# A change to a kernel

A Trainium2 kernel in raw Bass. Each change is traced through the code before it is run; then its result is given, and at the end why.

## The inputs

From the reference program:

~~~python
kernel_name = 'mk_prb_d1_jaxref_r8_cf0fcd'
_drawn_inputs = setup_inputs
def setup_inputs(seed: int=0):
    np.random.seed(seed)
    _w = jnp.asarray
    def _L0_attn_setup():
        import jax, jax.numpy as jnp
        import numpy as np
        N_HEAD = 16
        NEG_INF = jnp.finfo(jnp.float32).min
        key = jax.random.key(seed)
        k1, k2, k3, k4 = jax.random.split(key, 4)
        B, T, C = (4, 256, 128)
        x = jax.random.normal(k1, (B, T, C), dtype=jnp.float32)
        w_attn = jax.random.normal(k2, (C, 3 * C), dtype=jnp.float32) * C ** (-0.5)
        w_proj = jax.random.normal(k3, (C, C), dtype=jnp.float32) * C ** (-0.5)
        decay_raw = jax.random.normal(k4, (N_HEAD,), dtype=jnp.float32)
        return {'x': x, 'w_attn': w_attn, 'w_proj': w_proj, 'decay_raw': decay_raw}
    _L0_attn_in = _L0_attn_setup()
    def _L0_ffn_setup():
        import jax, jax.numpy as jnp
        import numpy as np
        B, T, D = (2, 256, 128)
        E, DFF, TOPK = (8, 512, 2)
        TEMPERATURE = 1.0
        key = jax.random.key(seed)
        k_x, k_w1, k_w2, k_r = jax.random.split(key, 4)
        x = jax.random.normal(k_x, (B, T, D), dtype=jnp.float32)
        W1 = jax.random.normal(k_w1, (E, DFF, D), dtype=jnp.float32) * 0.02
        W2 = jax.random.normal(k_w2, (E, D, DFF), dtype=jnp.float32) * 0.02
        Wr = jax.random.normal(k_r, (E, D), dtype=jnp.float32) * 0.02
        return {'x': x, 'W1': W1, 'W2': W2, 'Wr': Wr}
    _L0_ffn_in = _L0_ffn_setup()
    _d = {'L0_attn_x': _L0_attn_in['x'], 'L0_attn_w_attn': _L0_attn_in['w_attn'], 'L0_attn_w_proj': _L0_attn_in['w_proj'], 'L0_attn_decay_raw': _L0_attn_in['decay_raw'], 'L0_ffn_W1': _L0_ffn_in['W1'], 'L0_ffn_W2': _L0_ffn_in['W2'], 'L0_ffn_Wr': _L0_ffn_in['Wr']}
    _x0 = _d['L0_attn_x']
    _d['L0_attn_x'] = jax.random.normal(jax.random.fold_in(jax.random.key(seed), 1), (8, 512, 128), dtype=_x0.dtype)
    del _x0
    return _d
def setup_inputs(seed=0):
    import zlib
    import numpy as np
    out = dict(_drawn_inputs(seed))
    spreads = {}
    factors = {}
    for name, (base, spread) in spreads.items():
        noise = np.random.default_rng([zlib.crc32(name.encode()), seed]).standard_normal(out[name].shape)
        drawn = base * np.exp(spread * noise) if base else spread * noise
        out[name] = jnp.asarray(drawn.astype(out[name].dtype))
    for name, factor in factors.items():
        out[name] = (out[name] * factor).astype(out[name].dtype)
    return out
~~~

## The kernel

This version passes the check below. Parts that the changes do not touch are left out, as marked.

~~~python
from contextlib import ExitStack
import concourse.bass as bass
from concourse import mybir
F32 = mybir.dt.float32
F32R = mybir.dt.float32r
I32 = mybir.dt.int32
U32 = mybir.dt.uint32
BF16 = mybir.dt.bfloat16
ALU = mybir.AluOpType
ACT = mybir.ActivationFunctionType
AX = mybir.AxisListType
P = 128
BATCH, SEQ, C = 8, 512, 128
HEADS = 16
HD = C // HEADS
QUADS = 4
QROWS = P // QUADS
GROUPS = HEADS // QUADS
NGROUP = BATCH * GROUPS
TILES = SEQ // P
NTILE = BATCH * TILES
EXPERTS, DFF = 8, 512
FT = DFF // P
EPS = 1e-5
SCALE = float(HD) ** -0.5
NEG = -3.0e38
KINDS = 6
HEAD_ROWS = KINDS * HD
STRIP = 2 * QROWS
UNITS = 10
P1_TILES = (((0, 3),), ((0, 2), (384, 0)), ((0, 1), (256, 1)), ((0, 3),), ((0, 2), (384, 0)))
DVE_BATCHES, POOL_BATCHES = (0, 1, 3, 4, 6, 7), (2, 5)
ROUTE = {2: {0: ("R1",), 1: ("R2",), 3: ("R3",)},
         3: {0: ("R4",), 1: ("R5",), 3: ("R6",)},
         4: {0: ("R7", "GX"), 1: ("CT",), 3: ("R8",)},
         5: {0: ("R9",), 3: ("R10",)},
         6: {0: ("R11",), 3: ("R12",)},
         7: {0: ("R13",), 3: ("R14",)},
         8: {0: ("R15",)},
         11: {0: ("R16",)},
         12: {0: ("R17",)}}
FIRST_SEND_SLOT = 8
ALL_UNITS = UNITS * NGROUP
TOPK = 2
EARLY = {0: (("VL", 12), ("LN", 4), ("LN", 5)),
         1: (("NX", 16), ("VS", 12), ("LC", 4), ("LN", 6), ("LN", 7), ("CZ", 1)),
         2: (("XB", 16), ("XS", 16), ("NX", 20), ("LC", 8), ("LN", 8), ("LN", 9)),
         3: (("VL", 16), ("XB", 20), ("XS", 20), ("VS", 16), ("NX", 24), ("LC", 12), ("LN", 10), ("LN", 11), ("CZ", 2)),
         4: (("VL", 20), ("XB", 24), ("XS", 24), ("VS", 20), ("NX", 28), ("LC", 16), ("LN", 12), ("LN", 13))}
EARLY_1 = (("VL", 24), ("XB", 28), ("XS", 28), ("VS", 24), ("LC", 20), ("LN", 14), ("LN", 15), ("CZ", 3), ("VL", 28),
           ("VS", 28), ("LC", 24), ("LC", 28))
SENDS = 3
SECOND_PICK_SLOT = FIRST_SEND_SLOT + -(-NTILE // SENDS)
SLOTS = (BATCH * SEQ * TOPK + EXPERTS * (P - 1)) // P
RING = 8
ROWS_LAG = 2
ROW = C + 2
TOKEN_ROW = 1 + ROW
NOWHERE = 1 << 20
WIDE = C + EXPERTS
POOL_NORMS = (1, 2, 3)
NORM_PARTS = (slice(0, TILES), slice(TILES, 4 * TILES), slice(4 * TILES, NTILE))
VCOL = HD + 1
VROW = HEADS * VCOL + QROWS - VCOL + 1
ACT_UNITS = 2
FILLS = 8
PICKS_STEP, GAP_STEP = 12, 13
TWO23 = 8388608.0
LAST_SLOT = NGROUP + 5
def score_place(tile, quad):
    pair, strip = quad // 2, quad % 2
    i = {3: 3 * pair, 2: 3 * pair + 1, 0: 3 * pair + 1, 1: 2}[tile]
    return 2 * i + strip, {3: 0, 2: 0, 0: 384, 1: pair * 256}[tile]
def probs_place(tile, quad):
    pair, strip = quad // 2, quad % 2
    if tile == 2:
        return 5 * pair + 4, strip * 256
    return 5 * pair + strip + (0 if tile == 0 else 2), 384 if tile == 3 else 0
def slot_steps(n):
    steps = []
    def step(kind, index, limit, *more):
        if 0 <= index < limit:
            steps.append((kind, index - n, *more))
    def per_batch(kind, phase):
        if (n - phase) % GROUPS == 0:
            b = (n - phase) // GROUPS
            if 0 <= b < BATCH and b >= {"XT": 2, "V": 1}.get(kind, 0 if kind in ("YT", "PJ") else 1):
                steps.append((kind, b * GROUPS - n))
    def route(i):
        for kind in ROUTE.get(n, {}).get(i, ()):
            steps.append((kind, 0))
    def p1(i):
        step("P1", n, NGROUP, i)
        route(i)
        if n == 0:
            steps.extend(EARLY.get(i, ()))
        if n == 1 and i == 0:
            steps.extend((kind, c - n) for kind, c in EARLY_1)
    if n == NGROUP + 1:
        steps.append(("MI", 0))
    step("KD", n + 1, NGROUP)
    step("QD", n + 1, NGROUP)
    p1(0)
    step("TE", n - 1, NGROUP, 0, 2)
    per_batch("KA", -3)
    per_batch("QA", -2)
    per_batch("VR", -2)
    per_batch("V", -1)
    per_batch("YT", 8)
    step("SA", n, NGROUP)
    step("PV", n - 2, NGROUP, 0)
    p1(1)
    per_batch("KR", -3)
    per_batch("QR", -2)
    step("TE", n - 1, NGROUP, 2, 4)
    step("PV", n - 2, NGROUP, 1)
    per_batch("KM", -3)
    per_batch("QM", -2)
    if n == NGROUP + 4:
        steps += [("MD", 0, 1), ("MU", 0, 2)]
    per_batch("PJ", 8)
    if n == NGROUP + 4:
        for s in range(2, SLOTS):
            steps.append(("MD", 0, s))
            if s + 2 < SLOTS:
                steps.append(("MU", 0, s + 1))
    if n == SECOND_PICK_SLOT:
        steps.append(("SR", 0))
    pick = int(n > SECOND_PICK_SLOT)
    first = SENDS * (n - (SECOND_PICK_SLOT + 1 if pick else FIRST_SEND_SLOT))
    if 0 <= first < NTILE:
        steps.append(("SC", 0, pick, first, min(NTILE, first + SENDS)))
    if n < FILLS:
        steps.append(("FL", 0, n))
    p1(2)
    step("TE", n - 1, NGROUP, 4, 6)
    step("PV", n - 2, NGROUP, 2)
    per_batch("KL", -3)
    per_batch("QL", -2)
    p1(3)
    step("TE", n - 1, NGROUP, 6, 8)
    step("PV", n - 2, NGROUP, 3)
    per_batch("KW", -3)
    per_batch("QW", -2)
    per_batch("XT", -4)
    p1(4)
    step("TE", n - 1, NGROUP, 8, 10)
    if n == NGROUP + 2:
        steps.append(("MU", 0, 0))
    step("NT", n - 3, NGROUP)
    if n == NGROUP + 2:
        steps += [("MD", 0, 0), ("MU", 0, 1)]
    if n in (NGROUP - 2, NGROUP - 1, NGROUP):
        steps.append(("WL", 0, n - (NGROUP - 2)))
    return steps
PROLOGUE = [
    ("BN", 0, 0, 0, 4), ("RS", 0, 0), ("NX", 0), ("WU", 18), ("XB", 0), ("KA", 0), ("QA", 0), ("WU", 16),
    ("BN", 0, 1, 4, 16), ("RS", 0, 1), ("NP", 4), ("NP", 8), ("NP", 12),
    ("KR", 0), ("QR", 0), ("KM", 0), ("QM", 0), ("LN", 0), ("LN", 1),
    ("KL", 0), ("QL", 0), ("KW", 0, 0), ("QW", 0, 0), ("KD", 0), ("QD", 0), ("KW", 0, 1), ("QW", 0, 1),
    ("VL", 0), ("XB", 4), ("LN", 2), ("LN", 3), ("CZ", 0),
    ("BN", 0, 2, 16, 20), ("BN", 0, 2, 20, 24), ("VL", 4), ("XB", 8), ("XS", 8),
    ("BN", 0, 2, 24, 28), ("VL", 8), ("XB", 12), ("XS", 12), ("BN", 0, 2, 28, 32), ("RS", 0, 2),
    ("V0", 0), ("VS", 4), ("VS", 8), ("LC", 0)]
MISC_KINDS = ("KA", "QA", "VL", "NT", "YT", "PJ", "CT")
def misc_uses():
    uses = {}
    for kind, d, *_ in PROLOGUE:
        if kind in MISC_KINDS:
            uses[kind, d] = len(uses)
    for n in range(LAST_SLOT):
        for kind, d, *_ in slot_steps(n):
            if kind in MISC_KINDS:
                uses[kind, n + d] = len(uses)
    return uses
MISC = misc_uses()
class At:
    def __init__(self, c):
        self.c = c
    def groups(self, per, more=0):
        return per * self.c + more
    def batches(self, per, more=0):
        return per * (self.c // GROUPS) + more
    def misc(self, kind, more=0):
        return MISC[kind, self.c] + more
    def misc_before(self, kind, groups, more=0):
        return MISC[kind, self.c - groups] + more
    @property
    def g(self):
        return self.c % GROUPS
    def ring(self, size):
        return self.c % size
    @property
    def parity(self):
        return self.c // GROUPS % 2
def run_prologue(steps):
    for kind, d, *more in PROLOGUE:
        if kind in steps:
            steps[kind](At(d), *more)
def run_slots(steps):
    for n in range(LAST_SLOT):
        for kind, d, *more in slot_steps(n):
            if kind in steps:
                steps[kind](At(n + d), *more)
def build(nc, x_in, w_attn, w_proj, decay_raw, w1t, w2t, wrt, out):
    with ExitStack() as ctx:
        def sb(name, shape, dt=F32):
            return ctx.enter_context(nc.sbuf_tensor(name, shape, dt))
        def sem(name):
            return ctx.enter_context(nc.semaphore(name))
        xt_dram = nc.dram_tensor("xt_dram", (BATCH - 2, P, SEQ), F32).ap()
        v_dram = nc.dram_tensor("v_dram", (BATCH - 1, P, TILES * WIDE), F32).ap()
        rows_dram = nc.dram_tensor("rows_dram", (SLOTS * P, ROW), F32).ap()
        k_dram, q_dram = (nc.dram_tensor(name, (2, HEADS * HEAD_ROWS, SEQ), BF16).ap() for name in ("k_dram", "q_dram"))
        picked_dram = nc.dram_tensor("picked_dram", (BATCH * SEQ * TOPK, C), F32).ap()
        ps1 = ctx.enter_context(nc.psum_tensor("ps1", [P, 4, 512], F32))
        psT = ctx.enter_context(nc.psum_tensor("psT", [P, 2, 512], F32))
        psO = ctx.enter_context(nc.psum_tensor("psO", [P, 512], F32))
        psM = ctx.enter_context(nc.psum_tensor("psM", [P, 512], F32))
        ident = sb("ident", [P, P])
        minus_half = sb("minus_half", [P, NTILE])
        w_qkv = sb("w_qkv", [P, 3 * C + EXPERTS])
        w_q = sb("w_q", [P, C])
        wo = sb("wo", [P, C])
        decay = sb("decay", [P, HEADS])
        decay_in = sb("decay_in", [P, HEADS])
        dec_neg = sb("dec_neg", [P, HEADS])
        dec_abs = sb("dec_abs", [P, HEADS])
        dec_exp = sb("dec_exp", [P, HEADS])
        dec_log = sb("dec_log", [P, HEADS])
        wdist = sb("wdist", [P, HEADS, SEQ])
        w2 = wdist[:, HEADS // 2:, :].rearrange("p h s -> p (h s)")
        slot_w1 = [wdist[:, j, :] for j in range(RING)]
        assert RING <= HEADS // 2
        x_all = sb("x_all", [P, NTILE, C])
        xn_all = sb("xn_all", [P, NTILE, TOKEN_ROW])
        mean = sb("mean", [P, NTILE])
        between = sb("between", [P, NTILE])
        var_eps = sb("var_eps", [P, NTILE])
        rstd = sb("rstd", [P, NTILE])
        xt = sb("xt", [P, 2, SEQ])
        values = sb("values", [P, 2, TILES, VROW])
        value_cols = values[:, :, :, 0:HEADS * VCOL].rearrange("p a t (h d) -> p a t h d", d=VCOL)
        v_back = sb("v_back", [P, TILES, WIDE])
        y = sb("y", [P, 2, TILES, C])
        yt = sb("yt", [P, SEQ])
        k_parts, q_parts = (sb(name, [P, 3, SEQ], BF16) for name in ("k_parts", "q_parts"))
        k_rows, q_rows = (sb(name, [P, 4, 2, SEQ], BF16) for name in ("k_rows", "q_rows"))
        row_max = sb("row_max", [P, 2, TILES, QUADS])
        scores = sb("scores", [P, 2, UNITS, SEQ])
        probs = sb("probs", [P, 2, UNITS, SEQ])
        early_part = probs[:, 1].rearrange("p u k -> p (u k)")
        dist, log_dist = early_part[:, 0:SEQ], early_part[:, SEQ:2 * SEQ]
        xt_early = early_part[:, 2 * SEQ:BATCH * SEQ].rearrange("p (b s) -> p b s", s=SEQ)
        stats = early_part[:, BATCH * SEQ:BATCH * SEQ + NTILE * 6].rearrange("p (t k) -> p t k", k=6)
        ones, before = (sb(name, [P, P], BF16) for name in ("ones", "before"))
        logits = sb("logits", [P, NTILE * EXPERTS])
        masked, pick1, pick2, places_f = (
            sb(name, [P, NTILE, EXPERTS]) for name in ("masked", "pick1", "pick2", "places_f"))
        picks = sb("picks", [P, NTILE, EXPERTS], BF16)
        counts = sb("counts", [P, NTILE + 1, EXPERTS])
        picked = probs[:].rearrange("p a u k -> p (a u k)")[:, 0:NTILE * TOPK * C].rearrange(
            "p (t k c) -> p t k c", k=TOPK, c=C)
        hidden_t = scores[:, 0, 0:2, :]
        slot_xt = scores[:, 0, 2, 0:2 * P].rearrange("p (r c) -> p r c", c=P)
        slot_y = [scores[:, 0, 3 + j // TILES, j % TILES * C:(j % TILES + 1) * C] for j in range(RING)]
        row_ring = sb("row_ring", [P, RING, ROW])
        slot_rows = [row_ring[:, j, :] for j in range(RING)]
        row_words = row_ring[:].rearrange("p r k -> p (r k)")
        past = row_words[:, 0:SLOTS * EXPERTS].rearrange("p (s e) -> p s e", e=EXPERTS)
        first_free = SLOTS * EXPERTS
        slot_no, slot_expert = (row_words[:, first_free + k * SLOTS:first_free + (k + 1) * SLOTS] for k in range(2))
        first_free += 2 * SLOTS
        top1, top2, best, gap_exp, place = (row_words[:, first_free + k * NTILE:first_free + (k + 1) * NTILE]
                                            for k in range(5))
        first_free += 5 * NTILE
        empty_row = row_words[:, first_free:first_free + ROW]
        assert first_free + ROW <= RING * ROW
        o_rows = sb("o_rows", [P, 2, SEQ])
        rden = sb("rden", [P, TILES, QUADS])
        rank = sb("rank", [P, EXPERTS])
        gate1 = sb("gate1", [P, NTILE])
        gate2 = sb("gate2", [P, NTILE])
        n_slots = sb("n_slots", [P, EXPERTS])
        ends_a = sb("ends_a", [P, EXPERTS])
        ends_b = sb("ends_b", [P, EXPERTS])
        places = sb("places", [P, TOPK, NTILE], I32)
        row_ids = sb("row_ids", [P, TOPK, NTILE], I32)
        expert_at = sb("expert_at", [P, SLOTS], I32)
        consts_dma = sem("consts_dma")
        first_x_loaded = sem("first_x_loaded")
        x_loaded = [sem(f"x_loaded{n}") for n in range(2)]
        decay_loaded = sem("decay_loaded")
        xt_full = sem("xt_full")
        xt_copied = sem("xt_copied")
        vo_free = sem("vo_free")
        v_stored = [sem(f"v_stored{k}") for k in range(3)]
        v_loaded = sem("v_loaded")
        values_ready = sem("values_ready")
        k_first = sem("k_first")
        q_first = sem("q_first")
        logits_ready = sem("logits_ready")
        w_loaded = sem("w_loaded")
        less_act = sem("less_act")
        pool_consts = sem("pool_consts")
        w_q_ready = sem("w_q_ready")
        decay_ready = sem("decay_ready")
        wdist_ready = sem("wdist_ready")
        wdist_causal = sem("wdist_causal")
        stats_ready = sem("stats_ready")
        var_ready = sem("var_ready")
        rstd_ready = sem("rstd_ready")
        xn_ready = sem("xn_ready")
        xn_pool = sem("xn_pool")
        misc_full = sem("misc_full")
        misc_free = sem("misc_free")
        hi_ready = sem("hi_ready")
        rest_ready = sem("rest_ready")
        mid_ready = sem("mid_ready")
        k_written = sem("k_written")
        q_written = sem("q_written")
        k_loaded = [sem(f"k_loaded{g}") for g in range(GROUPS)]
        q_loaded = [sem(f"q_loaded{g}") for g in range(GROUPS)]
        p1_full = sem("p1_full")
        p1_free = sem("p1_free")
        less_max = sem("less_max")
        turned = sem("turned")
        exp_ready = sem("exp_ready")
        pv_full = sem("pv_full")
        o_ready = sem("o_ready")
        den_ready = sem("den_ready")
        xt_stored = sem("xt_stored")
# ... lines 333 to 339 left out
        rows_sent = sem("rows_sent")
# ... lines 341 to 357 left out
        def xt_start(b):
            return xt[:, b, :] if b < 2 else xt_early[:, b - 2, :]
        def v_stage(b):
            flat = (probs[:, 0].rearrange("p u k -> p (u k)")[:, b * TILES * WIDE:(b + 1) * TILES * WIDE] if b < 6 else
                    o_rows[:].rearrange("p r k -> p (r k)")[:, 0:TILES * WIDE] if b == 6 else
                    y[:].rearrange("p r t c -> p (r t c)")[:, 0:TILES * WIDE])
            return flat.rearrange("p (t k) -> p t k", k=WIDE)
        def wait_staged(eng, b):
            eng.wait_ge(vo_free, b + 1)
            eng.wait_ge(misc_free, MISC["VL", b * GROUPS] + 1)
        def wait_v_stored(eng, last):
            eng.wait_ge(v_stored[0], 16 * 5)
            if last:
                eng.wait_ge(v_stored[1], 16)
                eng.wait_ge(v_stored[2], 16)
        def xt_bank(b):
            return psM[:] if b == 0 else psT[:, b % 2]
        def parts_bank(kind, at):
            return ps1[:, 2] if kind == "QA" and at.c == 0 else psM[:]
        half, w2_rows = EXPERTS * DFF // 2, w2t.rearrange("e (f p) c -> p (e f) c", p=P)
        w2_parts = (
            (w2[:, :half].rearrange("p (f c) -> p f c", c=C), w2_rows[:, :EXPERTS * FT // 2]),
            (w2[:, half:].rearrange("p (f c) -> p f c", c=C), w2_rows[:, EXPERTS * FT // 2:]))
        def add_picked(engine, eng, batches, summed):
            for n, b in enumerate(batches):
                x = x_all[:, b * TILES:(b + 1) * TILES, :]
                eng.wait_ge(picked_loaded[b], 16)
                for k in range(TOPK):
                    engine.tensor_tensor(x, x, picked[:, b * TILES:(b + 1) * TILES, k, :], ALU.add
                                         ).then_inc(summed, 1)
                    eng.wait_ge(summed, TOPK * n + k + 1)
        def part_rows(dst, at, some):
            return dst[at.parity].rearrange("(r k) s -> r k s", k=KINDS)[some]
        def head_rows(at, first):
            if at.c > 0:
                return slice(0, P)
            return slice(0, QROWS) if first == 0 else slice(QROWS, P)
        with nc.Block() as block:
            @block.sync
            def _(sp):
                def x_rows(b):
                    return x_in[b].rearrange("(t p) c -> p t c", p=P)
# ... lines 400 to 402 left out
                sp.dma_start(w_qkv[:, 0:3 * C], w_attn).then_inc(w_loaded, 16)
                for n, (first, end) in enumerate(((1, 4), (4, BATCH))):
                    sp.dma_start(x_all[:, first * TILES:end * TILES, :],
                                 x_in[first:end].rearrange("b (t p) c -> p (b t) c", p=P)).then_inc(x_loaded[n], 16)
                    if n == 0:
                        sp.dma_start(w_qkv[:, 3 * C:], wrt).then_inc(consts_dma, 16)
                sp.dma_start(wo[:], w_proj).then_inc(consts_dma, 16)
                def fill_step(at, n):
                    if n == 0:
                        sp.wait_ge(slot_table, 2)
                    first, end = n * SLOTS // FILLS, (n + 1) * SLOTS // FILLS
                    sp.dma_start(rows_dram[first * P:end * P].rearrange("(s p) c -> p s c", p=P),
                                 empty_row.rearrange("p (s c) -> p s c", s=1).broadcast_to([P, end - first, ROW])
                                 ).then_inc(filled, 16)
                def xt_store(at):
                    b = at.c // GROUPS
                    sp.wait_ge(xt_copied, b + 1)
                    sp.dma_start(xt_dram[b - 2], xt_early[:, b - 2, :]).then_inc(xt_stored, 16)
                def values_store(at):
                    b = at.c // GROUPS
                    wait_staged(sp, b)
                    sp.dma_start(v_dram[b - 1], v_stage(b).rearrange("p t k -> p (t k)")
                                 ).then_inc(v_stored[max(0, b - 5)], 16)
                def values_load(at):
                    if at.c == GROUPS:
                        wait_v_stored(sp, True)
                    else:
                        sp.wait_ge(values_ready, at.batches(1))
                    sp.dma_start(v_back[:].rearrange("p t k -> p (t k)"),
                                 v_dram[bass.ds(at.batches(1, -1), 1)].rearrange("b p s -> p (b s)")
                                 ).then_inc(v_loaded, 16)
                def keys_write(at, part=1):
                    sp.wait_ge(misc_free, at.misc("KA", 1))
                    some = head_rows(at, part)
                    rows = part_rows(k_dram, at, some)
                    for first, n in ((0, 3), (3, 2), (5, 1)):
                        sp.dma_start(rows[:, first:first + n], k_parts[some, 0:n]
                                     ).then_inc(k_written if part else k_first, 16)
                def queries_write(at, part=1):
                    sp.wait_ge(misc_free, at.misc("QA", 1))
                    some = head_rows(at, part)
                    rows = part_rows(q_dram, at, some)
                    for part_no, (first, n) in enumerate(((0, 3), (3, 2), (5, 1))):
                        sp.dma_start(rows[:, first:first + n],
                                     q_parts[some, part_no:part_no + 1].broadcast_to([some.stop - some.start, n, SEQ])
                                     ).then_inc(q_written if part else q_first, 16)
                def rows_load(dst, src, at, loaded):
                    heads = src[at.parity].rearrange("(g a b r) s -> g b r a s", g=GROUPS, a=2, b=2)
                    for strip in range(2):
                        sp.dma_start(dst[strip * STRIP:strip * STRIP + HEAD_ROWS, at.ring(4)], heads[at.g, strip]
                                     ).then_inc(loaded[at.g], 16)
                def keys_load(at):
                    if at.c >= 4:
                        sp.wait_ge(p1_full, at.groups(UNITS, -3 * UNITS))
                    if at.c == 0:
                        sp.wait_ge(k_first, 48)
                    elif at.g == 0 or at.c == 1:
                        sp.wait_ge(k_written, at.batches(48, 48))
                    rows_load(k_rows, k_dram, at, k_loaded)
                def queries_load(at):
                    if at.c == 0:
                        sp.wait_ge(q_first, 48)
                    elif at.g == 0 or at.c == 1:
                        sp.wait_ge(q_written, at.batches(48, 48))
                    rows_load(q_rows, q_dram, at, q_loaded)
                def xt_step(at):
                    sp.wait_ge(xt_stored, 16 * (BATCH - 2))
                    sp.wait_ge(misc_free, at.misc_before("QA", GROUPS, 1))
                    sp.dma_start(xt[:, at.parity, :],
                                 xt_dram[bass.ds(at.batches(1, -2), 1)].rearrange("b p s -> p (b s)")
                                 ).then_inc(xt_loaded, 16)
# ... lines 474 to 476 left out
                def load_w1(s):
                    start = sp.value_load(expert_at[0:1, bass.ds(s, 1)], min_val=0, max_val=(EXPERTS - 1) * DFF)
                    sp.dma_start(slot_w1[s % RING], w1t[:, bass.ds(start, DFF)]).then_inc(w1_loaded[s % RING], 16)
                def load_rows(s):
                    sp.dma_start(slot_rows[s % RING], rows_dram[s * P:(s + 1) * P, :]
                                 ).then_inc(rows_loaded[s % RING], 16)
                def expert_loads(at, part):
                    sp.wait_ge(p1_free, ALL_UNITS - (2 - part) * UNITS)
                    if part == 0:
                        sp.wait_ge(slot_table, 6)
                        for s in range(RING):
                            load_w1(s)
                    else:
                        sp.dma_start(*w2_parts[part - 1]).then_inc(w2_dma, 16)
                def first_rows(at):
                    sp.wait_ge(rows_sent, 16 * TOPK * NTILE)
                    for s in range(RING):
                        load_rows(s)
                def next_loads(at, s):
                    if s + RING < SLOTS:
                        sp.wait_ge(up_full, s + 1)
                        load_w1(s + RING)
                    done = s - ROWS_LAG
                    if done >= 0 and done + RING < SLOTS:
                        sp.wait_ge(y_sent[done % RING], 16 * (done // RING + 1))
                        load_rows(done + RING)
# ... lines 503 to 509 left out
                for b in range(BATCH):
                    if b in DVE_BATCHES:
                        sp.wait_ge(dve_summed, TOPK * (DVE_BATCHES.index(b) + 1))
                    else:
                        sp.wait_ge(pool_summed, TOPK * (POOL_BATCHES.index(b) + 1))
                    sp.dma_start(out[b].rearrange("(t p) c -> p t c", p=P),
# ... lines 516 to 519 left out
            def _(pool):
# ... lines 521 to 541 left out
                def rstd_step(at, n):
                    tiles = NORM_PARTS[n]
                    pool.wait_ge(var_ready, 3 * n + 3)
                    nc.gpsimd.tensor_tensor(rstd[:, tiles], var_eps[:, tiles], minus_half[:, tiles], ALU.pow
                                            ).then_inc(rstd_ready, 1)
                def normalise_step(at):
                    b = at.c // GROUPS
                    pool.wait_ge(rstd_ready, 2)
                    for t in range(b * TILES, (b + 1) * TILES):
                        last = nc.gpsimd.tensor_scalar(xn_all[:, t, 3:], x_all[:, t, :], mean[:, t:t + 1],
                                                       rstd[:, t:t + 1], ALU.subtract, ALU.mult)
                    last.then_inc(xn_pool, 1)
                def logits_step(at):
                    b = at.c // GROUPS
                    wait_staged(pool, b)
                    nc.gpsimd.tensor_copy(logits[:].rearrange("p (t e) -> p t e", e=EXPERTS)[:, b * TILES:(b + 1) * TILES, :],
                                          v_stage(b)[:, :, C:]).then_inc(logits_ready, 1)
                def causal_step(at):
                    g = at.c
                    pool.wait_ge(wdist_ready, (g + 1) * QUADS)
                    w = wdist[:, g * QUADS:(g + 1) * QUADS, SEQ - P:]
                    nc.gpsimd.affine_select(out=w, in_=w, compare_op=ALU.is_ge, fill=-NEG, base=0,
                                            pattern=[[0, QUADS], [-1, P]], channel_multiplier=1
                                            ).then_inc(wdist_causal, 1)
                run_prologue({"RS": rstd_step, "NP": normalise_step, "CZ": causal_step, "LC": logits_step})
                def less_step(at, i):
# ... lines 568 to 570 left out
                    for strip in range(2):
                        u = 2 * i + strip
                        pool.wait_ge(p1_free, at.groups(UNITS, u + 1))
                        for k, (col, tile) in enumerate(P1_TILES[i]):
                            quad = 2 * (k if i == 2 else i // 3) + strip
                            part = scores[:, r, u, col:col + (tile + 1) * P]
                            last = nc.gpsimd.tensor_scalar(part, part, -1.0, row_max[:, r, tile, quad:quad + 1],
                                                           ALU.mult, ALU.add)
                        last.then_inc(less_max, 1)
                def send_step(at, pick, first, end):
                    if first == 0:
                        if pick == 0:
                            pool.wait_ge(filled, 16 * FILLS)
                        pool.wait_ge(rows_ready, pick + 1)
                    for t in range(first, end):
                        nc.gpsimd.indirect_dma_start(
                            out=rows_dram, out_offset=bass.IndirectOffsetOnAxis(ap=xn_all[:, t, 0:1].bitcast(U32), axis=0),
                            in_=xn_all[:, t, 1:], in_offset=None).then_inc(rows_sent, 16)
                def slot_send(at, s):
                    pool.wait_ge(y_ready, s + 1)
                    nc.gpsimd.nop(nofuse=True)
                    nc.gpsimd.indirect_dma_start(
                        out=picked_dram, out_offset=bass.IndirectOffsetOnAxis(
                            ap=slot_rows[s % RING][:, 0:1].bitcast(U32), axis=0),
                        in_=slot_y[s % RING], in_offset=None, bounds_check=last_row, oob_is_err=False
                    ).then_inc(y_sent[s % RING], 16)
                last_row = nc.gpsimd.to_reg(BATCH * SEQ * TOPK - 1)
                run_slots({"CZ": causal_step, "LC": logits_step, "P1": less_step, "SC": send_step, "MD": slot_send})
                add_picked(nc.gpsimd, pool, POOL_BATCHES, pool_summed)
            @block.scalar
            def _(act):
# ... lines 602 to 607 left out
                def ln_step(at):
                    h = at.c
                    if h == 0:
                        act.wait_ge(act_init, 3)
                        act.wait_ge(decay_ready, 1)
                    nc.scalar.activation(wdist[:, h, :], log_dist, ACT.Ln, bias=1.0, scale=decay[:, h:h + 1]
                                         ).then_inc(wdist_ready, 1)
                def xt_copy(at):
                    b = at.c // GROUPS
                    act.wait_ge(xt_full, b + 1)
                    nc.scalar.activation(xt_start(b), xt_bank(b), ACT.Copy).then_inc(xt_copied, 1)
                def wide_copy(at):
                    act.wait_ge(misc_full, at.misc("VL", 1))
                    nc.scalar.activation(v_stage(at.c // GROUPS)[:, 0:2, :],
                                         psO[:, 0:2 * WIDE].rearrange("p (t k) -> p t k", k=WIDE), ACT.Copy
                                         ).then_inc(vo_free, 1)
                def first_values(at):
                    wait_staged(act, 0)
                    nc.scalar.activation(value_cols[:, 0, :, :, 0:HD],
                                         v_stage(0)[:, :, 0:C].rearrange("p t (h d) -> p t h d", d=HD), ACT.Copy
                                         ).then_inc(values_ready, 1)
                def gap_step(at):
                    act.wait_ge(gates_step, GAP_STEP)
                    nc.scalar.activation(gap_exp, gap_exp, ACT.Exp).then_inc(gap_ready, 1)
                def counts_copy(at):
                    act.wait_ge(misc_full, at.misc("CT", 1))
                    nc.scalar.activation(counts[:].rearrange("p t e -> p (t e)"), psM[:, 0:(NTILE + 1) * EXPERTS], ACT.Copy
                                         ).then_inc(misc_free, 1)
                def less_act_step(at):
                    r = at.ring(2)
                    for u in range(ACT_UNITS):
                        act.wait_ge(p1_free, at.groups(UNITS, u + 1))
                        part = scores[:, r, u, :]
                        nc.scalar.activation(part, part, ACT.Identity, scale=-1.0, bias=row_max[:, r, TILES - 1, u:u + 1]
                                             ).then_inc(less_act, 1)
                def hi_step(kind, parts, written, first_written):
                    def step(at):
                        act.wait_ge(misc_full, at.misc(kind, 1))
                        if at.c > 0:
                            act.wait_ge(written, at.batches(48))
                        if at.c == GROUPS:
                            act.wait_ge(first_written, 48)
                        nc.scalar.activation(parts[:, 0], parts_bank(kind, at), ACT.Copy).then_inc(hi_ready, 1)
                    return step
                def mid_step(kind, number, parts):
                    def step(at):
                        act.wait_ge(rest_ready, at.batches(2, number))
                        nc.scalar.activation(parts[:, 1], parts_bank(kind, at), ACT.Copy).then_inc(mid_ready, 1)
                    return step
                def v_step(at):
                    act.wait_ge(v_loaded, at.batches(16))
                    act.wait_ge(pv_full, at.groups(1, -GROUPS))
                    nc.scalar.activation(value_cols[:, at.parity, :, :, 0:HD],
                                         v_back[:, :, 0:C].rearrange("p t (h d) -> p t h d", d=HD),
                                         ACT.Copy).then_inc(values_ready, 1)
                def exp_step(at, w0, w1):
                    if w0 == 0 and at.c >= 2:
                        act.wait_ge(pv_full, at.groups(1, -1))
                    if w0 == 0 and at.c == 0:
                        wait_v_stored(act, False)
                        act.wait_ge(logits_ready, 6)
                    if w0 == 0 and at.c == 1:
                        act.wait_ge(xt_stored, 16 * (BATCH - 2))
                    for w in range(w0, w1):
                        act.wait_ge(turned, at.groups(UNITS, w + 1))
                        nc.scalar.activation(probs[:, at.ring(2), w, :], psT[:, w % 2], ACT.Exp, scale=-1.0
                                             ).then_inc(exp_ready, 1)
                def pv_step(at, chunk):
                    if chunk == 3:
                        act.wait_ge(pv_full, at.groups(1, 1))
                        if at.c == 0:
                            wait_v_stored(act, True)
                            act.wait_ge(logits_ready, BATCH)
                        nc.scalar.activation(o_rows[:, at.ring(2), :], psO[:], ACT.Copy).then_inc(o_ready, 1)
                def yt_step(at):
                    act.wait_ge(misc_full, at.misc("YT", 1))
                    nc.scalar.activation(yt[:], psM[:], ACT.Copy).then_inc(misc_free, 1)
                def hidden_step(at, s):
                    s += 1
                    act.wait_ge(up_full, s + 1)
                    if s >= 2:
                        act.wait_ge(down_full, s - 1)
                    nc.scalar.activation(hidden_t[:, s % 2], ps1[:, s % 2], ACT.Silu).then_inc(hidden_ready, 1)
# ... lines 691 to 698 left out
            def _(dve):
# ... lines 700 to 709 left out
                def norm_sums(n):
# ... lines 711 to 722 left out
                    v.scalar_tensor_tensor(out=var, in0=gap, scalar=0.25, in1=var, op0=ALU.mult, op1=ALU.add
                                           ).then_inc(var_ready, 1)
                def norm_stats(at, n, first, end):
                    if first == NORM_PARTS[n].start:
                        dve.wait_ge((first_x_loaded, *x_loaded)[n], 16)
                    for t in range(first, end):
                        last = v.bn_stats(stats[:, t, :], x_all[:, t, :])
                    if end < NORM_PARTS[n].stop:
                        return
                    last.then_inc(stats_ready, 1)
# ... lines 733 to 739 left out
                def normalise(at):
                    b = at.c // GROUPS
                    dve.wait_ge(rstd_ready, 1 if b == 0 else 3)
                    for t in range(b * TILES, (b + 1) * TILES):
                        last = v.tensor_scalar(xn_all[:, t, 3:], x_all[:, t, :], mean[:, t:t + 1],
                                               rstd[:, t:t + 1], ALU.subtract, ALU.mult)
                    last.then_inc(xn_ready, 1)
                def rest_step(kind, number, parts):
                    def step(at):
                        dve.wait_ge(hi_ready, at.batches(2, number))
                        bank = parts_bank(kind, at)
                        nc.vector.tensor_tensor(bank, bank, parts[:, 0], ALU.subtract).then_inc(rest_ready, 1)
                    return step
                def lo_step(kind, number, parts):
                    def step(at):
                        dve.wait_ge(mid_ready, at.batches(2, number))
                        nc.vector.tensor_tensor(parts[:, 2], parts_bank(kind, at), parts[:, 1], ALU.subtract
                                                ).then_inc(misc_free, 1)
                    return step
                def wide_copy(at):
                    dve.wait_ge(misc_full, at.misc("VL", 1))
                    v.tensor_copy(v_stage(at.c // GROUPS)[:, 2:4, :],
                                  psM[:, 0:2 * WIDE].rearrange("p (t k) -> p t k", k=WIDE)).then_inc(misc_free, 1)
# ... lines 763 to 767 left out
                def step(instruction):
                    done[0] += 1
                    instruction.then_inc(gates_step, 1)
                    dve.wait_ge(gates_step, done[0])
                lg = logits[:].rearrange("p (t e) -> p t e", e=EXPERTS)
                def wide(t):
                    return t.rearrange("p (t a) -> p t a", a=1).broadcast_to([P, NTILE, EXPERTS])
                ranks = rank[:].rearrange("p (a e) -> p a e", a=1).broadcast_to([P, NTILE, EXPERTS])
                def best_of(src, top, pick):
                    step(v.tensor_reduce(top, src, AX.X, ALU.max))
                    step(v.tensor_tensor(pick[:], src, wide(top), ALU.is_equal))
                def best_rank(pick):
                    step(v.tensor_tensor(pick[:], pick[:], ranks, ALU.mult))
                    step(v.tensor_reduce(best, pick[:], AX.X, ALU.max))
                def first_best(pick):
                    step(v.tensor_tensor(pick[:], pick[:], wide(best), ALU.is_equal))
                def route_best1(at):
                    dve.wait_ge(logits_ready, BATCH)
                    dve.wait_ge(ident_ready, 4)
                    best_of(lg, top1, pick1)
                def route_rank1(at):
                    best_rank(pick1)
                def route_pick1(at):
                    first_best(pick1)
                    step(v.scalar_tensor_tensor(out=masked[:], in0=pick1[:], scalar=NEG, in1=lg,
                                                op0=ALU.mult, op1=ALU.add))
                def route_best2(at):
                    best_of(masked[:], top2, pick2)
                def route_rank2(at):
                    best_rank(pick2)
                def route_pick2(at):
                    first_best(pick2)
                    step(v.tensor_tensor(picks[:], pick1[:], pick2[:], ALU.add))
                    assert done[0] == PICKS_STEP
                def route_gap(at):
                    step(v.tensor_tensor(gap_exp, top2, top1, ALU.subtract))
                    assert done[0] == GAP_STEP
                def route_gates(at):
                    dve.wait_ge(gap_ready, 1)
                    step(v.tensor_scalar(gate1[:], gap_exp, 1.0, None, ALU.add))
                    step(v.reciprocal(gate1[:], gate1[:]))
                    step(v.tensor_tensor(gate2[:], gate1[:], gap_exp, ALU.mult))
                def running_sum(a, b, d):
                    v.tensor_copy(b[:, 0:d], a[:, 0:d])
                    step(v.tensor_tensor(b[:, d:], a[:, d:], a[:, 0:EXPERTS - d], ALU.add))
                def route_slots(at):
                    dve.wait_ge(misc_free, MISC["CT", 4] + 1)
                    step(v.tensor_scalar(n_slots[:], counts[:, NTILE, :], 1.0 / P,
                                         (P - 1.0) / P - (P - 1.0) / (2 * P), ALU.mult, ALU.add))
                    step(v.tensor_scalar(n_slots[:], n_slots[:], TWO23, None, ALU.add))
                    step(v.tensor_scalar(n_slots[:], n_slots[:], TWO23, None, ALU.subtract))
                def route_ends(at):
                    running_sum(n_slots, ends_a, 1)
                    running_sum(ends_a, ends_b, 2)
                    running_sum(ends_b, ends_a, 4)
                def route_starts(at):
                    step(v.tensor_tensor(ends_b[:], ends_a[:], n_slots[:], ALU.subtract))
                    step(v.tensor_scalar(ends_b[:], ends_b[:], float(P), None, ALU.mult))
                def route_places(at):
                    step(v.tensor_tensor(places_f[:], counts[:, 0:NTILE, :],
                                         ends_b[:].rearrange("p (a e) -> p a e", a=1).broadcast_to([P, NTILE, EXPERTS]),
                                         ALU.add))
                def place_of(k, pick):
                    step(v.tensor_tensor(pick[:], pick[:], places_f[:], ALU.mult))
                    step(v.tensor_reduce(place, pick[:], AX.X, ALU.add))
                    step(v.tensor_copy(places[:, k, :], place))
                def route_place1(at):
                    place_of(0, pick1)
                def route_place2(at):
                    place_of(1, pick2)
                def set_rows(k, gate):
                    v.tensor_copy(xn_all[:, :, 0].bitcast(I32), places[:, k, :])
                    v.tensor_copy(xn_all[:, :, 1].bitcast(I32), row_ids[:, k, :])
                    v.tensor_copy(xn_all[:, :, 2], gate[:]).then_inc(rows_ready, 1)
                def route_first(at):
                    dve.wait_ge(slot_table, 5)
                    set_rows(0, gate1)
                def spread(t, axis, n):
                    return t.rearrange("p (a b) -> p a b", **{axis: 1}).broadcast_to([P, SLOTS, EXPERTS])
                def route_past(at):
                    step(v.tensor_tensor(past, spread(slot_no, "b", SLOTS), spread(ends_a[:], "a", EXPERTS), ALU.is_ge))
                    step(v.tensor_reduce(slot_expert, past, AX.X, ALU.add))
                def route_experts(at):
                    step(v.tensor_scalar(slot_expert, slot_expert, EXPERTS - 1.0, float(DFF), ALU.min, ALU.mult))
                    v.tensor_copy(expert_at[:], slot_expert).then_inc(slot_table, 1)
                def p1_step(at, i):
# ... lines 854 to 859 left out
                    for strip in range(2):
# ... lines 861 to 863 left out
                        for k, (col, tile) in enumerate(P1_TILES[i]):
                            quad = 2 * (k if i == 2 else i // 3) + strip
                            n = (tile + 1) * P
                            last = nc.vector.tensor_tensor_reduce(
# ... lines 868 to 871 left out
                def send_second(at):
                    dve.wait_ge(rows_sent, 16 * NTILE)
                    set_rows(1, gate2)
# ... lines 875 to 887 left out
                def pj_step(at):
                    dve.wait_ge(misc_full, at.misc("PJ", 1))
                    x = x_all[:, bass.ds(at.batches(TILES), TILES), :]
                    nc.vector.tensor_tensor(x, psM[:].rearrange("p (t c) -> p t c", t=TILES), x,
                                            ALU.add).then_inc(misc_free, 1)
                def token_copy(s):
                    dve.wait_ge(slot_xt_full, s + 1)
                    v.tensor_copy(slot_xt[:, s % 2], ps1[:, 2 + s % 2, 0:P]).then_inc(slot_xt_ready, 1)
                def first_tokens(at):
                    token_copy(0)
                    token_copy(1)
                def next_tokens(at, s):
                    if s + 2 < SLOTS:
                        token_copy(s + 2)
                def slot_out(at, s):
                    dve.wait_ge(down_full, s + 1)
                    v.tensor_scalar(slot_y[s % RING], psT[:, s % 2, 0:C], slot_rows[s % RING][:, 1:2], None,
                                    ALU.mult).then_inc(y_ready, 1)
# ... lines 906 to 914 left out
            def _(pe):
                pe.wait_ge(ident_ready, 4)
                mm = nc.tensor.matmul
                def misc_use(at, kind):
                    if MISC[kind, at.c]:
                        pe.wait_ge(misc_free, at.misc(kind))
                def transposes(src):
                    for t in range(TILES):
                        last = nc.tensor.transpose(psM[:, t * P:(t + 1) * P], src(t), ident[:])
                    last.then_inc(misc_full, 1)
                def warm_up(at):
                    for _ in range(at.c):
                        mm(ps1[:, 3, 0:P], ident[:], ident[:], start=True, stop=True)
                def xt_turn(at):
                    b = at.c // GROUPS
                    if b in POOL_NORMS:
                        pe.wait_ge(xn_pool, b)
                    else:
                        pe.wait_ge(xn_ready, 1 if b == 0 else b - 2)
                    if b >= 3:
                        pe.wait_ge(xt_copied, b - 1)
                    for t in range(TILES):
                        last = nc.tensor.transpose(xt_bank(b)[:, t * P:(t + 1) * P], xn_all[:, b * TILES + t, 3:], ident[:])
                    last.then_inc(xt_full, 1)
                def wide_step(at):
# ... lines 940 to 942 left out
                    if b == 0:
                        pe.wait_ge(consts_dma, 32)
                    else:
                        pe.wait_ge(vo_free, b)
                    for t in range(TILES):
                        bank = psO if t < 2 else psM
                        last = mm(bank[:, t % 2 * WIDE:(t % 2 + 1) * WIDE], xt_start(b)[:, t * P:(t + 1) * P],
                                  w_qkv[:, 2 * C:], start=True, stop=True)
                    last.then_inc(misc_full, 1)
                def counts_step(at):
                    misc_use(at, "CT")
                    pe.wait_ge(gates_step, PICKS_STEP)
                    mm(psM[:, 0:NTILE * EXPERTS], before[:], picks[:].rearrange("p t e -> p (t e)"), start=True, stop=False)
                    mm(psM[:, NTILE * EXPERTS:(NTILE + 1) * EXPERTS], ones[:], picks[:, NTILE - 1, :], start=False, stop=False)
                    for t in range(NTILE - 1):
                        last = mm(psM[:, (t + 1) * EXPERTS:(NTILE + 1) * EXPERTS], ones[:],
                                  picks[:, t:t + 1, :].broadcast_to([P, NTILE - t, EXPERTS]),
                                  start=False, stop=t == NTILE - 2)
                    last.then_inc(misc_full, 1)
                def all_heads_step(kind, w):
                    def step(at):
                        if at.c > 0:
                            misc_use(at, kind)
                        elif kind == "KA":
                            pe.wait_ge(xt_copied, 1)
                        if kind == "KA" and (at.c >= 2 * GROUPS):
                            pe.wait_ge(xt_loaded, at.batches(16, -16))
                        if at.c == 0:
                            pe.wait_ge(w_q_ready, 2)
                        mm(parts_bank(kind, at), w, xt[:, at.parity, :], start=True, stop=True).then_inc(misc_full, 1)
                    return step
                def p1_step(at, i):
# ... lines 975 to 980 left out
                    for k, (col, tile) in enumerate(P1_TILES[i]):
                        pair = k if i == 2 else i // 3
                        n = (tile + 1) * P
                        for strip in range(2):
# ... lines 985 to 991 left out
                def turn_step(at, w0, w1):
                    for w in range(w0, w1):
                        pair, v = w // 5, w % 5
                        pe.wait_ge(less_max, at.groups(UNITS - ACT_UNITS, 4 if pair == 0 else 8))
                        pe.wait_ge(less_act, at.groups(ACT_UNITS, ACT_UNITS))
                        if at.c == 0 and w == 0:
                            pe.wait_ge(xt_copied, BATCH)
                        if at.c * UNITS + w >= 2:
# ... lines 1000 to 1002 left out
                        elif v < 4:
                            blocks = [(t, 1, 2 * pair + v - 2) for t in range(1, 4)] + [(3, 3, 2 * pair + v - 2)]
                        else:
                            blocks = [(t, 2, 2 * pair + strip) for strip in range(2) for t in range(2, 4)]
                        for place, (t, key, quad) in enumerate(blocks):
# ... lines 1008 to 1012 left out
                def pv_step(at, chunk):
                    if chunk == 0 and at.c == 0:
                        pe.wait_ge(vo_free, BATCH)
                    if chunk == 0 and at.c > 0:
                        pe.wait_ge(o_ready, at.groups(1))
                    if chunk == 0 and at.g == 0:
                        pe.wait_ge(values_ready, at.batches(1, 1))
                    tile = (0, 1, 3, 2)[chunk]
# ... lines 1021 to 1028 left out
                def nt_step(at):
                    misc_use(at, "NT")
                    pe.wait_ge(o_ready, at.groups(1, 1))
                    transposes(lambda t: o_rows[:, at.ring(2), t * P:(t + 1) * P])
                def yt_step(at):
                    misc_use(at, "YT")
                    transposes(lambda t: y[:, at.parity, t, :])
                def pj_step(at):
                    misc_use(at, "PJ")
                    for t in range(TILES):
                        last = mm(psM[:, t * C:(t + 1) * C], yt[:, t * P:(t + 1) * P], wo[:], start=True, stop=True)
                    last.then_inc(misc_full, 1)
                def turn_tokens(s):
                    pe.wait_ge(rows_loaded[s % RING], 16 * (s // RING + 1))
                    if s >= 2:
                        pe.wait_ge(slot_xt_ready, s - 1)
                    nc.tensor.transpose(ps1[:, 2 + s % 2, 0:P], slot_rows[s % RING][:, 2:], ident[:]
                                        ).then_inc(slot_xt_full, 1)
                def up(s):
                    pe.wait_ge(slot_xt_ready, s + 1)
                    pe.wait_ge(w1_loaded[s % RING], 16 * (s // RING + 1))
                    if s >= 2:
                        pe.wait_ge(hidden_ready, s - 1)
                    for f in range(FT):
                        last = mm(ps1[:, s % 2, f * P:(f + 1) * P], slot_w1[s % RING][:, f * P:(f + 1) * P],
                                  slot_xt[:, s % 2], start=True, stop=True)
                    last.then_inc(up_full, 1)
                def first_slots(at):
                    pe.wait_ge(slot_table, 6)
                    pe.wait_ge(p1_free, ALL_UNITS)
                    turn_tokens(0)
                    turn_tokens(1)
                    up(0)
                def next_slot(at, s):
                    up(s + 1)
                    if s + 2 < SLOTS:
                        turn_tokens(s + 2)
# ... lines 1066 to 1085 left out
def kernel(L0_attn_x, L0_attn_w_attn, L0_attn_w_proj, L0_attn_decay_raw, L0_ffn_W1, L0_ffn_W2, L0_ffn_Wr):
# ... lines 1087 to 1100 left out
    args = [nc.dram_tensor(k, v.shape, mybir.dt.from_np(v.dtype), kind="ExternalInput").ap() for k, v in arrays.items()]
    out = nc.dram_tensor("out", (BATCH, SEQ, C), F32, kind="ExternalOutput").ap()
# ... lines 1103 to 1105 left out
~~~

## The check

Each version is built for the chip and then run in the instruction-level simulator with its race detector on. The run must end, and the outputs must be finite and agree with the reference within bounds. A version can fail by a data race, a semaphore race, a deadlock, NaN or inf, wrong values, a read of memory that it has not written, or a refusal by the build. The simulator fills memory that was never written with NaN and refuses most reads of bytes that still belong to an earlier tile.

## Change 1, to the kernel above

~~~diff
--- before.py
+++ after.py
@@ -49,8 +49,8 @@
          4: (("VL", 20), ("XB", 24), ("XS", 24), ("VS", 20), ("NX", 28), ("LC", 16), ("LN", 12), ("LN", 13))}
 EARLY_1 = (("VL", 24), ("XB", 28), ("XS", 28), ("VS", 24), ("LC", 20), ("LN", 14), ("LN", 15), ("CZ", 3), ("VL", 28),
            ("VS", 28), ("LC", 24), ("LC", 28))
-SENDS = 3
-SECOND_PICK_SLOT = FIRST_SEND_SLOT + -(-NTILE // SENDS)
+SENDS = 5
+SECOND_PICK_SLOT = FIRST_SEND_SLOT + -(-2 * NTILE // SENDS)
 SLOTS = (BATCH * SEQ * TOPK + EXPERTS * (P - 1)) // P
 RING = 8
 ROWS_LAG = 2
@@ -127,9 +127,12 @@
     if n == SECOND_PICK_SLOT:
         steps.append(("SR", 0))
     pick = int(n > SECOND_PICK_SLOT)
-    first = SENDS * (n - (SECOND_PICK_SLOT + 1 if pick else FIRST_SEND_SLOT))
-    if 0 <= first < NTILE:
-        steps.append(("SC", 0, pick, first, min(NTILE, first + SENDS)))
+    k = n - (SECOND_PICK_SLOT + 1 if pick else FIRST_SEND_SLOT)
+    first, end = SENDS * k // 2, min(NTILE, SENDS * (k + 1) // 2)
+    if n == NGROUP:
+        end = NTILE
+    if 0 <= first < end:
+        steps.append(("SC", 0, pick, first, end))
     if n < FILLS:
         steps.append(("FL", 0, n))
     p1(2)
~~~

### Trace

1. The diff, in order.
 - Constants: `SENDS` goes from 3 to 5, and `SECOND_PICK_SLOT` becomes `8 + ceil(64/5)`. This moves the "SR" step and touches `rows_ready`, `rows_sent` and columns 0 to 2 of `xn_all`.
 - `slot_steps`: the tiles for "SC" now come from `SENDS * k // 2` to `SENDS * (k + 1) // 2`, with `end = NTILE` forced at `n == NGROUP`. This touches the indirect writes to `rows_dram` and the count in `rows_sent`. No new buffer, bank or operand appears.

2. Constants. NTILE is 32, NGROUP is 32 and LAST_SLOT is 37. `-(-2 * NTILE // SENDS)` is -(-64 // 5) = 13, so `SECOND_PICK_SLOT` is 21 (it was 8 + 11 = 19). The average rate is 2.5 tiles per slot, below the old 3.

3. Does the first pick cover each tile once? With k = n - 8:
 - n=8: 0 to 2.
 - n=9: 2 to 5.
 - n=14 (k=6): 15 to 17.
 - n=19 (k=11): 27 to 30.
 - n=20 (k=12): 30 to 32.
 - n=21: `pick` is int(21 > 21) = 0, first is 65//2 = 32 and end is 32, so there is no step.

 The intervals meet end to end, giving 32 sends and `rows_sent` = 512.

4. Can the switch to the second pick hang or overwrite rows still being read? `send_second` does `dve.wait_ge(rows_sent, 16 * NTILE)`, which is 512, then `set_rows(1, gate2)`. That call rewrites `xn_all[:, :, 0]`, `[1]` and `[2]`.
 - The vector engine reaches SR in slot 21, and the pool has issued its 32 sends by slot 20 without needing SR.
 - The pool's first send of the second pick is at n=22, where `first == 0` makes it do `pool.wait_ge(rows_ready, pick + 1)`, that is 2. No further send can be issued before the rewrite, so 512 can be reached only by all 32 first-pick sends. This handover is exact.

5. Does the start of the first pick lack anything? At n=8 the pool still waits `filled` to 16 * 8 and `rows_ready` to 1. The fills run for n in 0 to 7, as `n < FILLS` states. FIRST_SEND_SLOT is unchanged, so the routing that leads to `rows_ready` keeps its place. Closed.

6. Second pick, by hand, with k = n - 22:
 - n=22: 0 to 2.
 - n=23: 2 to 5.
 - n=27 (k=5): 12 to 15.
 - n=31 (k=9): 22 to 25.
 - n=32 (k=10): first = 25, end would be 27, but `if n == NGROUP: end = NTILE` makes it 32. Tiles 25 to 31 go out, seven sends, and the pick is complete: 64 sends, `rows_sent` = 1024.

 Does it stop there?
 - n=33 (k=11): first = 55//2 = 27 and end = min(32, 60//2) = 30. The override holds only at n == 32. The guard `0 <= first < end` is 0 <= 27 < 30, so a step is appended and tiles 27, 28, 29 are sent again.
 - n=34 (k=12): first = 30, end = min(32, 32) = 32. Tiles 30 and 31 are sent again.
 - n=35 (k=13): first = 32, end = 32, nothing.
 - n=36: first = 35 against 32, nothing.

 Slots 33 and 34 are inside `range(LAST_SLOT)`, so the five extra sends are real. The total is 69 sends, and `rows_sent` ends at 1104.

7. Are the extra sends held back? In `send_step` the waits stand under `if first == 0`, and first is 27 and 30. On the pool queue "P1" ends with n=31. "MD", which waits for `y_ready`, first comes at the end of slot 34, after that slot's "SC". The sends for 25 to 31, 27 to 29 and 30 to 31 therefore go out one after another with no wait.

8. Who consumes the count? `first_rows` does `sp.wait_ge(rows_sent, 16 * TOPK * NTILE)`, 1024, and then `load_rows(s)` for s in 0 to 7, reading `rows_dram`. Nothing printed waits for 1104. Can 1024 be met by different increments? The Trainium skill's DMA page says that two DMAs in flight sharing one semaphore can fill each other's count, and that DMAs through the same engine are not ordered in completion. So an increment from the repeated send of tile 27 can stand in for one still missing from the original send of tile 31. The sum 1024 then does not say that the 64 distinct sends have landed. The last 80 increments are not ordered with this wait.

9. Does the same fault touch memory? Each repeat writes `xn_all[:, t, 1:]` to the rows named in `xn_all[:, t, 0:1]`, both unchanged since `set_rows(1, gate2)`, so it puts the same bytes into the same rows of `rows_dram`.
 - Original and repeat are unordered writes to one row.
 - `load_rows` may read a row while a repeat writes it.

 This is a data race on `rows_dram` as well, reached through run-time indices. The values would be identical, so finite wrong values need an original that is late behind the early count.

10. Other effects. Is there a hang? The wait at 1024 is below the total of 1104, so it ends. `next_loads` gates later row loads on `y_sent`, not on `rows_sent`. `slot_send` uses its own `y_sent` semaphores. The mapping of "MI" and "WL" is in left-out lines (503 to 509), but `first_rows` itself is printed. Nothing added is a new kind of instruction, and no space grows.

11. Weighing. Both pick schedules are sound through n=32. The forced end at n=32 is not remembered at n=33 and n=34, so five sends are repeated, and the wait for 1024 on `rows_sent` can be met by different sets of increments out of 1104. That semaphore fault holds on every schedule. The unordered accesses to `rows_dram` are the close rival, if the detector follows indirect addresses. A pass would need both to go unseen, since repeated rows carry equal data. The forecast is a semaphore race, with a data race second.

Verdict before the run: it fails with a semaphore race (chance of passing: 12 in 100).

### Result

The version failed with a data race.

~~~text
RaceCondition: Single-core race (core 0)
WRITE(rows_dram) without proper synchronization with prior op WRITE(rows_dram) that updates rows_sent to 960, but this WRITE only waited on rows_sent >= 512. Both are SDMA packets (numbered per (queue, engine) ring, over the whole run, in the order their producers registered them): prior is packet #59 on SWDGE queue 0 (qPoolDynamic) engine 0; current is packet #64 on SWDGE queue 0 (qPoolDynamic) engine 0: same ring (engine 0), but no packet from #59 up to (not including) #64 carries DMB or WB, and a bit on the later packet itself orders nothing before it. Remedy: DMB or WB on the earlier packe [cut]
Prior Instruction I-2436 :  PL DMACopy out=[dt.float32@rows_dram_set:[[130, 9088], [1, 130]]] in=[dt.float32@xn_all_set+3538:[[4192, 128], [1, 130]], dt.uint32@xn_all_set+3537:[[4192, 128], [1, 1]], R[Pool_last_index_2434]] queue=qPoolDynamic mode=Copy oob_is_err=True cce_op=AluOpType.bypass single_packet=False ant_dge_precooked=False  update:S[rows_sent]+=16
Current Instruction I-2451 :  PL DMACopy out=[dt.float32@rows_dram_set:[[130, 9088], [1, 130]]] in=[dt.float32@xn_all_set+3538:[[4192, 128], [1, 130]], dt.uint32@xn_all_set+3537:[[4192, 128], [1, 1]], R[Pool_last_index_2449]] queue=qPoolDynamic mode=Copy oob_is_err=True cce_op=AluOpType.bypass single_packet=False ant_dge_precooked=False  update:S[rows_sent]+=16
~~~

## Trying a fix

Steps 6 and 9 found this. The prior write, count 960 and packet #59, is the sixtieth send; the current one is packet #64. Both read `xn_all` word 3537 = 27 * 131, tile 27, sent at n=32 and again at n=33. A repair must stop sends after `NGROUP`.

~~~diff
--- before.py
+++ after.py
@@ -132,5 +132,5 @@
     if n == NGROUP:
         end = NTILE
-    if 0 <= first < end:
+    if n <= NGROUP and 0 <= first < end:
         steps.append(("SC", 0, pick, first, end))
     if n < FILLS:
~~~

Slots 33 and 34 now append no "SC" step, so the second pick sends each tile once and `rows_sent` ends at 1024, exactly what `first_rows` awaits. The rate, the handover at slot 21 and the forced end at n=32 stay. The remaining risk is a fault hidden behind the first message, perhaps in the seven sends of slot 32 or in left-out lines; no wait or buffer changes, so a pass is likely. Chance of passing: 94 in 100.

The patched version passed the check.

The run confirms that the guard cures the fault: each pick now sends each tile once. It gives up no overlap and no part of the change. The pass says nothing of a chip, where the patched version was not run. By the printed ranges, dropping `if n == NGROUP:` and `end = NTILE` would also cure it, with the last tiles going out at n=33 and n=34, but no run tried that. So a repair need not stop the sends after `NGROUP`, as was said before the run; it is enough to keep each tile to one send per pick.

## Why change 1 failed

The rule that decides the case is in the message and on the Trainium skill's DMA page: sharing a ring does not order two writes, so a second write to the same rows needs a wait for the first one's completion. `send_step` has no such wait between tiles of one pick.

Before the change none was needed. The ranges advanced by a fixed `SENDS`, each began where the last ended, and the first start past the end, 33 at n=31 in the second pick, failed `first < NTILE`.

On a chip the repeated bytes are equal, so this pair alone is harmless. By that DMA page, however, extra increments can fill `rows_sent` to 1024 before an original lands, so `first_rows` could load stale rows (not run).

The trace in hindsight. The cause was found in step 6 and the reported pair in step 9; step 11 put the semaphore race ahead of the data race. The semaphore fault of step 8 is real in the code: the increments of the repeats are ordered neither after the wait for 1024 nor after the increments that it counts. But the missing order between the two writes holds on every schedule as well, since by step 7 no wait stands between them. The repeat is issued on Pool without needing the wait in `first_rows`, so the write pair can be met first.

Step 11 further made the race depend on whether "the detector follows indirect addresses", a doubt for which it gave no ground. Step 9's remark on identical values bears on harm, not on whether two accesses race.

The trace's interval counts, 69 sends and 1104 stand on recount. Its second fault, the early 1024, is absent from the patched version, which makes exactly 64 sends.

To carry over. When a send schedule forces its last range early, evaluate the range formula for every later slot too. If two scatters can write the same rows, as when one is repeated with unchanged indices, look for a completion wait between the two writes before turning to what their shared count does to a later reader.
